# A change to a kernel

A Trainium2 kernel in Tile. Each change is traced through the code before it is run; then its result is given, and at the end why.

## The inputs

The reference program's inputs, by name, type and shape:

~~~text
x: float32 [16, 64, 256]
ctx_768: float32 [16, 1024, 192]
L0_xattn_Wq: float32 [256, 256]
L0_xattn_bq: float32 [256]
L0_xattn_Wk: float32 [256, 192]
L0_xattn_bk: float32 [256]
L0_xattn_Wv: float32 [256, 192]
L0_xattn_bv: float32 [256]
L0_attn_w_qkv: float32 [256, 768]
L0_attn_ln_w: float32 [256]
L0_attn_w_proj: float32 [256, 256]
L0_ffn_gate_w: float32 [8, 256]
L0_ffn_w1: float32 [8, 256, 704]
L0_ffn_w2: float32 [8, 704, 256]
L0_ffn_w3: float32 [8, 256, 704]
L0_ffn_sw1: float32 [256, 384]
L0_ffn_sw2: float32 [384, 256]
L0_ffn_sw3: float32 [256, 384]
L1_xattn_Wq: float32 [256, 256]
L1_xattn_bq: float32 [256]
L1_xattn_Wkv: float32 [512, 192]
L1_xattn_bkv: float32 [512]
L1_xattn_Wo: float32 [256, 256]
L1_xattn_bo: float32 [256]
L1_attn_attention_mask: int32 [4, 512]
L1_attn_ln_attn_g: float32 [256]
L1_attn_ln_attn_b: float32 [256]
L1_attn_Wq: float32 [256, 256]
L1_attn_bq: float32 [256]
L1_attn_Wk: float32 [256, 256]
L1_attn_bk: float32 [256]
L1_attn_Wv: float32 [256, 256]
L1_attn_bv: float32 [256]
L1_attn_ln_conv_g: float32 [256]
L1_attn_ln_conv_b: float32 [256]
L1_attn_conv_w: float32 [256, 64, 4]
L1_attn_conv_b: float32 [256]
L1_attn_ln_boom_g: float32 [256]
L1_attn_ln_boom_b: float32 [256]
L1_attn_Wb: float32 [1024, 256]
L1_attn_bb: float32 [1024]
L1_attn_Wu: float32 [256, 1024]
L1_attn_bu: float32 [256]
L1_ffn_router_W: float32 [256, 8]
L1_ffn_router_b: float32 [8]
L1_ffn_W1: float32 [8, 256, 1024]
L1_ffn_b1: float32 [8, 1024]
L1_ffn_W2: float32 [8, 1024, 256]
L1_ffn_b2: float32 [8, 256]
L2_xattn_Wq: float32 [256, 512]
L2_xattn_Wk: float32 [192, 512]
L2_xattn_Wv: float32 [192, 512]
L2_xattn_Wo: float32 [512, 256]
L2_xattn_bo: float32 [256]
L2_attn_theta_log: float32 [128]
L2_attn_nu_log: float32 [128]
L2_attn_gamma_log: float32 [128]
L2_attn_B_re: float32 [128, 256]
L2_attn_B_im: float32 [128, 256]
L2_attn_C_re: float32 [256, 128]
L2_attn_C_im: float32 [256, 128]
L2_attn_D: float32 [256]
L2_ffn_Wg: float32 [256, 8]
L2_ffn_bg: float32 [8]
L2_ffn_W1: float32 [8, 256, 1024]
L2_ffn_W2: float32 [8, 256, 1024]
L2_ffn_W3: float32 [8, 1024, 256]
L3_xattn_Wq: float32 [256, 512]
L3_xattn_Wk: float32 [192, 512]
L3_xattn_Wv: float32 [192, 512]
L3_xattn_Wo: float32 [512, 256]
L3_xattn_bo: float32 [256]
L3_attn_in_proj_w: float32 [256, 1024]
L3_attn_conv_w: float32 [512, 1, 3]
L3_attn_conv_b: float32 [512]
L3_attn_x_proj_w: float32 [512, 544]
L3_attn_dt_proj_w: float32 [512, 512]
L3_attn_dt_proj_b: float32 [512]
L3_attn_out_proj_w: float32 [512, 256]
L3_attn_A_log: float32 [512, 16]
L3_attn_D_param: float32 [512]
L3_ffn_k0: bool [512, 1024]
L3_ffn_k1: bool [1024, 1024]
L3_ffn_k2: bool [1024, 256]
L3_ffn_s0: float32 []
L3_ffn_s1: float32 []
L3_ffn_s2: float32 []
~~~

## The kernel

This version passes the check below. Parts that the changes do not touch are left out, as marked.

~~~python
from contextlib import ExitStack, nullcontext
from types import SimpleNamespace
import numpy as np
import concourse.bass as bass
import concourse.tile as tile
from concourse import mybir
from concourse.masks import make_causal_mask, make_identity, make_upper_triangular
F32 = mybir.dt.float32
I32 = mybir.dt.int32
U8 = mybir.dt.uint8
AF = mybir.ActivationFunctionType
ALU = mybir.AluOpType
# ... lines 13 to 15 left out
T = B * S
NT = T // 128
KEYS, CD = 1024, 192
HC = CD // 2
NK = KEYS // 128
E = 8
# ... lines 22 to 34 left out
class Net:
    def __init__(self, tc, a):
# ... lines 37 to 42 left out
        self.routed = None
# ... lines 44 to 49 left out
    def mm(self, out, pairs):
        for n, (lhsT, rhs) in enumerate(pairs):
# ... lines 52 to 54 left out
    def warm(self, out, n):
        for _ in range(n):
# ... lines 57 to 68 left out
    def add_to_x(self, i, ps):
        self.nc.vector.tensor_tensor(
            self.xs[:, i, :], self.xs[:, i, :], ps, ALU.add
        )
    def col(self, name, n=0, rows=128):
        at = VEC_AT[name] + n
        return self.vecs[:rows, at : at + 1]
# ... lines 76 to 79 left out
    def pack(self, ahead=True):
# ... lines 81 to 83 left out
        if ahead:
# ... lines 85 to 89 left out
    def carve(self, rows, *shape):
        n = int(np.prod(shape))
        v = self.ring_tile[:rows, self.ring_at : self.ring_at + n]
# ... lines 93 to 96 left out
        elif len(shape) == 3:
# ... lines 98 to 127 left out
    def norm(self, src, eps, out, put):
        nc = self.nc
        for i in range(NT):
# ... lines 131 to 144 left out
    def norm_x(self):
        self.htok = self.act.tile([128, NT, D], F32, tag="htok", name="htok")
        self.hT = self.act.tile([128, 2, T], F32, tag="hT", name="hT")
        self.norm(
            self.xs, 1e-5, lambda i: self.htok[:, i, :],
            lambda i, ps: self.evict(self.hT[:, :, i * 128 : (i + 1) * 128], ps),
        )
    def more_ctx(self, pool):
        for _ in range(2):
# ... lines 154 to 157 left out
            self.ctxT.append(cT)
            self.ctx.append(ck)
# ... lines 160 to 210 left out
    def pack_L0_room(self):
        self.slot()
        rooms = []
        for _ in range(3):
# ... lines 215 to 220 left out
            rooms.append((qs, kT, self.carve(128, D), qk, p16, [p16T[:, j] for j in range(2)]))
        return rooms
    def L0_first(self):
        nc = self.nc
        wq, wk, wv = self.pack(ahead=False)
# ... lines 226 to 231 left out
        def fetch(i):
            got = [self.fetch_ctx(2 * i + par, tokens=False) for par in range(2)]
            for par, (_, ck) in enumerate(got):
                nc.sync.dma_start(ck, self.a["ctx"][2 * i + par])
            return got
        with self.tc.manual_schedule(engines={mybir.EngineType.PE}):
# ... lines 238 to 247 left out
            for half in range(2):
                cols = bass.ts(half, 512)
                for ch in range(2):
                    rows = HC + ch
                    ps = self.misc([rows, 512])
                    self.mm(ps, [(wk[:, o, ch * HC : ch * HC + rows], qT[:, o, cols]) for o in range(2)])
                    self.evict(qp[:rows, ch, cols], ps)
# ... lines 255 to 300 left out
            for n in range(NT + 2):
                got = (n, *scores(n)) if n < NT else None
# ... lines 303 to 327 left out
            while attn.go():
                next(shared, None)
            for _ in shared:
# ... lines 331 to 355 left out
    ):
# ... lines 357 to 367 left out
        def normalized(i):
            if i < 2:
                self.carry(i, self.lp.tile([128, 4, D], F32, tag="p", bufs=2, name="p"))
            else:
                self.carry(i, tag="o", bufs=1)
            mv, rs = self.norm_tile(self.xs[:, i, :], 1e-5)
            o = self.lp.tile([128, D], F32, tag="o", bufs=1, name="o")
            nc.vector.tensor_scalar(o, self.xs[:, i, :], mv[:, 0:1], rs, ALU.subtract, ALU.mult)
            nc.gpsimd.tensor_tensor(self.xs[:, i, :], self.xs[:, i, :], bo, ALU.add)
            hT[i] = self.lp.tile([128, 2, 128], F32, tag="hT", bufs=2, name="hT")
            self.evict(hT[i], self.transposed(o, 0 if i else warm))
        def queries(i):
            ps = large([128, 4, 128])
            for m in range(4):
                self.mm(
                    ps[:, m, :], [(wq[:, c, m * 128 : (m + 1) * 128], hT[i][:, c, :]) for c in range(2)],
                )
            qT = self.lp.tile([128, 4, 128], F32, tag="qT", bufs=1, name="qT")
            nc.vector.tensor_scalar(qT, ps, 64**-0.5, None, ALU.mult)
            qpT[i] = qT, [
                [self.lp.tile([128, 8, S], F32, tag=f"qp{n}", bufs=3, name=f"qp{n}") for _ in range(2)]
                for n in range(2)
            ]
        def with_keys(i, n):
            qT, qp = qpT[i]
            ps = [large([128, 4, 2, S]) for _ in range(2)]
            for hp in range(4):
                for r in range(2):
                    rows = slice(64 * r, 64 * r + 64)
                    self.mm(
                        ps[r][:, hp].rearrange("p b q -> p (b q)"),
                        [(wkT[rows, hp, 128 * n : 128 * n + 128], qT[rows, hp, :])],
# ... lines 400 to 405 left out
        def scores(i, par, g, sums, ctx, between):
            qp = qpT[i][1]
            sc = [self.lps.tile([128, KEYS], F32, tag="sc", bufs=2, name="sc") for _ in range(2)]
            for n in range(2):
                if n and between is not None:
                    with_keys(*between)
                for u in range(2):
                    h = 4 * g + 2 * u
                    for kh in range(2):
                        rows = slice(64 * kh, 64 * kh + 64) if n else slice(0, 128)
                        at = slice(KEYS, KEYS + 512) if n else bass.ts(kh, 512)
                        nc.tensor.matmul(
                            sc[u][:, bass.ts(kh, 512)],
                            qp[n][par][rows, h : h + 2, :].rearrange("p h q -> p (h q)"), ctx[0][rows, at],
# ... lines 420 to 455 left out
        def shares(sums):
# ... lines 457 to 459 left out
            for par in range(2):
                for r in range(2):
                    rows = slice(64 * r, 64 * r + 64)
                    self.mm(
                        pr[32 * r : 32 * r + 4, par, :], [(r8[rows, 4 * par : 4 * par + 4], self.ident[rows, rows])]
# ... lines 465 to 473 left out
        def values(onT):
            ps = [self.misc([128, 2, 128]) for _ in range(2)]
            for n in range(2):
                for hp in range(4):
                    for r in range(2):
                        rows = slice(64 * r, 64 * r + 64)
                        w, x = (
                            (wv0[:, 2 * hp + r, :], onT[0][:, 2 * hp + r]) if n else
                            (wv1[rows, hp, :], onT[1][rows, hp])
                        )
                        nc.tensor.matmul(
                            ps[hp // 2][rows, hp % 2, :], w, x.rearrange("p b q -> p (b q)"),
# ... lines 486 to 494 left out
        with self.tc.manual_schedule(engines={mybir.EngineType.PE}):
            first()
            normalized(0)
            queries(0)
# ... lines 499 to 501 left out
            steps = [(i, par, g) for i in range(NT) for par in range(2) for g in range(2)]
            one = tile = None
            for k in range(len(steps) + 2):
# ... lines 505 to 518 left out
                if one is not None:
                    pT = self.lp.tile([128, NK, 2, 128], F32, tag="pT", bufs=1, name="pT")
                    keys_first(one["p"][0], pT[:, :, 0, :])
# ... lines 522 to 524 left out
                if one is not None:
                    keys_first(one["p"][1], pT[:, :, 1, :])
# ... lines 527 to 529 left out
                if now is not None:
                    between = (i + 1, g) if par and i + 1 < NT else None
# ... lines 532 to 535 left out
                if one is not None:
                    averages(one["x"], pT, one["ctx"][1], one["onT"])
# ... lines 538 to 540 left out
                if one is not None and one["x"][1:] == (1, 1):
                    tile = one
                if now is not None and (par, g) == (0, 1):
                    if i + 2 < NT:
                        normalized(i + 2)
                    if i + 1 < NT:
                        queries(i + 1)
                one = now
# ... lines 549 to 564 left out
    def causal_attention(self, wqkv, wproj):
        nc = self.nc
        s = SimpleNamespace(ready=0, next=0, turned=0, work=[], behind=[])
# ... lines 568 to 575 left out
        self.routed = self.route_setup(2)
        def normalized(i, o):
            x = self.xs[:, i, :]
# ... lines 579 to 581 left out
        def tile(i):
            if not rooms:
                rooms.extend(self.pack(ahead=False))
# ... lines 585 to 606 left out
            for _ in range(3):
# ... lines 608 to 620 left out
            sc = [self.lps.tile([128, 2, 512], F32, tag="sc", bufs=2, name="sc") for _ in range(2)]
            for c in range(2):
                for b in range(2):
                    for j in range(4):
                        rows = slice(32 * j, 32 * j + 32)
                        at = (2 * c + b) * S
                        self.mm(
                            sc[j // 2][:, j % 2, at : at + S],
                            [(qs[rows, c, b].rearrange("p h q -> p (h q)"), kT[rows, c, b * S : (b + 1) * S])],
# ... lines 630 to 643 left out
            for _ in range(3):
# ... lines 645 to 666 left out
            for c in range(2):
                for par in range(2):
                    rows = slice(64 * par, 64 * par + 64)
                    for j in range(4):
                        n = 4 * c + j
                        nc.tensor.matmul(
                            o[32 * j : 32 * j + 32, par, c * 128 : c * 128 + 128],
                            v[rows, 32 * n : 32 * n + 32], p16T[j // 2][rows, 2 * (j % 2) + c, :], start=True, stop=True,
# ... lines 675 to 690 left out
            yield
            yield
            po = self.misc([128, D])
            self.mm(po, [(yT[:, c].rearrange("p r q -> p (r q)"), wproj[:, c, :]) for c in range(2)])
            self.add_to_x(i, po)
            if i % 2:
                s.behind.append(routing(i // 2))
            yield
        def routing(g):
            if not g:
                self.htok = self.act.tile([128, NT, D], F32, tag="htok", name="htok")
                self.hT = self.act.tile([128, 2, T], F32, tag="hT", name="hT")
            for t in range(2):
                i = 2 * g + t
                normalized(i, self.htok[:, i, :])
                self.keep_row(i)
            for _ in range(2):
                yield
            for t in range(2):
                i = 2 * g + t
                cols = slice(i * 128, (i + 1) * 128)
                self.evict(self.hT[:, :, cols], self.transposed(self.htok[:, i, :], (6, 5, 6, 5, 0, 0, 0, 8)[i]))
                yield
            ps = self.misc([128, 2, E])
            for t in range(2):
                cols = slice((2 * g + t) * 128, (2 * g + t + 1) * 128)
                self.mm(ps[:, t, :], [(self.hT[:, c, cols], self.gate_w[:, c, :]) for c in range(2)])
            s.turned = g + 1
            for _ in self.route(self.routed, ps, 2 * g, warm=((12, 2), (11, 0), (2, 4), (6, 0))[g]):
                yield
                yield
        def go():
            if len(s.work) < 3 and s.next < s.ready:
                s.work.append(tile(s.next))
                s.next += 1
            for w in list(s.work):
                if next(w, s) is s:
                    s.work.remove(w)
            if s.behind and next(s.behind[0], s) is s:
                s.behind.pop(0)
            return s.work or s.next < NT or s.behind
        s.go = go
        return s
    def pack_L1_xattn(self):
        self.slot()
        return tuple(self.load(f"L1x_{n}") for n in ("WqT", "K", "V", "Wo")) + (self.load_row("L1x_bo"),)
    def L1_xattn(self):
        nc = self.nc
        wq, wk, wv, wo, bo = self.pack()
        sel, own = self.pair_masks()
        sels = [self.lp.tile([40, 2, 128], F32, name=f"sels{n}") for n in range(2)]
        rTs = [self.lp.tile([40, 2, S], F32, name=f"rT{n}") for n in range(2)]
        for t in sels + rTs:
            nc.gpsimd.memset(t, 0.0)
        for h in range(2):
            nc.sync.dma_start(sels[0][32 * h : 32 * h + 8], sel[:, h])
            for half in range(2):
                at = 64 * half
                nc.sync.dma_start(sels[1][32 * h : 32 * h + 8, :, at : at + 64], sel[:, h, :, 64 - at : 128 - at])
        bias = self.lp.tile([128, D], F32, name="bias")
        def biases():
            bv = self.lp.tile([128, 2, 128], F32, name="bv")
            for c in range(2):
                nc.vector.tensor_scalar(bv[:, c, :], self.ones, self.col("L1x_bv", c), None, ALU.mult)
            ps = self.misc([128, D])
            self.mm(ps, [(bv[:, c, :], wo[:, c, :]) for c in range(2)] + [(self.ones[:1, :], bo)])
# ... lines 757 to 763 stand in the diff
            nc.gpsimd.tensor_tensor(self.xs[:, i, :], self.xs[:, i, :], bias, ALU.add)
            yield
            hT = self.lp.tile([128, 2, 128], F32, tag="hT", bufs=2, name="hT")
            self.evict(hT, self.transposed(o, 0 if i else 18))
            yield
            ps = self.misc([128, 2, 128])
            for m in range(2):
                self.mm(ps[:, m, :], [(wq[:, c, m * 128 : (m + 1) * 128], hT[:, c, :]) for c in range(2)])
            qs[i] = [self.lp.tile([128, 2, 2, 2, S], F32, tag=f"qs{n}", bufs=3, name=f"qs{n}") for n in range(2)]
            for m in range(2):
                for h in range(2):
                    nc.vector.tensor_scalar(
                        qs[i][0][:, m, :, h, :], ps[:, m, :].rearrange("p (b s) -> p b s", s=S),
                        self.col("L1x_bq", m), self.pair4[:, h : h + 1], ALU.add, ALU.mult,
                    )
            for r in range(2):
                nc.sync.dma_start(qs[i][1][64 * r : 64 * r + 64], qs[i][0][64 - 64 * r : 128 - 64 * r])
            yield
        kv = {}
        def keys_values(b):
            cT, _ = self.fetch_cut_ctx(b, tokens=False)
            kT = self.lp.tile([128, 2, KEYS], F32, tag="kT", bufs=2, name="kT")
            v = self.lp.tile([128, NK, D], F32, tag="v", bufs=2, name="v")
            kv[b] = kT, v
            def half(kh):
                return slice(64 * kh, 64 * kh + 64)
            def keys(o):
                cols = slice(o * 128, (o + 1) * 128)
                ps = [self.misc([128, 512]) for _ in range(2)]
                for kh in range(2):
                    nc.tensor.matmul(ps[kh], wk[:, kh, cols], cT[:, bass.ts(kh, 512)], start=True, stop=False)
                for kh in range(2):
                    nc.tensor.matmul(
                        ps[kh], wk[half(kh), 2, cols], cT[half(kh), KEYS : KEYS + 512], start=False, stop=True
                    )
                nc.vector.tensor_scalar(kT[:, o, :512], ps[0], self.col("L1x_bk", o), None, ALU.add)
                nc.scalar.activation(kT[:, o, 512:], ps[1], AF.Identity, bias=self.col("L1x_bk2", o))
            def values(s):
                ps = [self.misc([128, 2, D]) for _ in range(2)]
                for u in range(2):
                    at = (2 * s + u) * 128
                    for kh in range(2):
                        nc.tensor.matmul(
                            ps[kh][:, u, :], cT[:, 512 * kh + at : 512 * kh + at + 128], wv[:, 0, :],
                            start=u == 0, stop=False,
                        )
                for u in range(2):
                    at = (2 * s + u) * 128
                    for kh in range(2):
                        nc.tensor.matmul(
                            ps[kh][:, u, :], cT[half(kh), KEYS + at : KEYS + at + 128], wv[half(kh), 1, :],
                            start=False, stop=u == 1,
                        )
                for kh in range(2):
                    self.evict(v[:, 4 * kh + 2 * s : 4 * kh + 2 * s + 2, :], ps[kh])
            return [lambda: keys(0), lambda: values(0), lambda: keys(1), lambda: values(1)]
        def scores(b, g, sums):
            kT = kv[b][0]
            sc = [self.lps.tile([128, KEYS], F32, tag="sc", bufs=2, name="sc") for _ in range(2)]
            c = g // 2
            for kh in range(2):
                at = bass.ts(kh, 512)
                for u in range(2):
                    j = (2 * g + u + 2 * kh) % 4
                    rows = slice(32 * j, 32 * j + 32)
                    self.mm(
                        sc[u][:, at],
                        [(qs[b // 2][kh][rows, c, b % 2].rearrange("p h q -> p (h q)"), kT[rows, c, at])],
                    )
            return [self.exp_rows(sc[u], sums[:, 2 * g + u : 2 * g + u + 1]) for u in range(2)]
        def averages(b, g, pT, o):
            v = kv[b][1]
            for t in range(NK):
                for u in range(2):
                    n = 2 * g + u
                    j = (n + 2 * t) % 4
                    nc.tensor.matmul(
                        o[32 * j : 32 * j + 32, t % 2, n // 4, :], v[:, t, 32 * n : 32 * n + 32], pT[u][:, t, :],
                        start=t < 2, stop=t >= NK - 2,
                    )
        def shares(sums, par, rT):
            r8 = self.lp.tile([128, 8], F32, tag="r8", bufs=2, name="r8")
            nc.vector.reciprocal(r8, sums)
            pr = self.misc([40, S])
            for h in range(2):
                rows = slice(64 * h, 64 * h + 64)
                self.mm(pr[32 * h : 32 * h + 8, :], [(r8[rows, :], self.ident[rows, rows])])
            for h in range(2):
                nc.scalar.copy(rT[32 * h : 32 * h + 8, par, :], pr[32 * h : 32 * h + 8, :])
        def own_columns(o, ym, par):
            y = ym[:, :, :, par, :]
            nc.vector.tensor_scalar(y, o[:, :, :, :S], own[:, 0:1], None, ALU.mult)
            nc.vector.scalar_tensor_tensor(y, o[:, :, :, S:], own[:, 1:2], y, ALU.mult, ALU.add)
        def weigh(ym, rT):
            ps = self.misc([128, 2, 2, 2, S])
            for e in range(2):
                for c in range(2):
                    self.mm(ps[:, e, c].rearrange("p b q -> p (b q)"), [(sels[e][:, c, :], rT.rearrange("n b q -> n (b q)"))])
            nc.vector.tensor_tensor(ym, ym, ps, ALU.mult)
        def project(i, yT):
            po = self.misc([128, D])
            self.mm(po, [(yT[:, e, c].rearrange("p b q -> p (b q)"), wo[:, 2 * e + c, :]) for e in range(2) for c in range(2)])
# ... lines 866 to 879 stand in the diff
                now, pT = None, []
                if held is not None:
                    hb, hg, p, hs = held
                    for u in range(2):
                        pT.append(self.keys_first(p[u]))
                if k < len(steps):
                    b, g = steps[k]
                    if not g:
                        sums = self.lp.tile([128, 8], F32, tag="sums", bufs=3, name="sums")
                        more = keys_values(b + 1) if b + 1 < B else None
                    if not k:
                        more.pop(0)()
                    now = (b, g, scores(b, g, sums), sums)
                for piece in work.pop((k, "early"), ()):
                    piece()
                if k < len(steps):
                    if more:
                        more.pop(0)()
                    if not b:
# ... lines 899 to 906 stand in the diff
                        o = self.lps.tile([128, 2, 2, 128], F32, tag="o", bufs=1, name="o")
                    averages(hb, hg, pT, o)
                for piece in work.pop((k, "late"), ()):
                    piece()
                if held is not None and hg == 3:
                    i, par = hb // 2, hb % 2
                    if not par:
                        ym = self.lp.tile([128, 2, 2, 2, S], F32, tag="ym", bufs=2, name="ym")
                    own_columns(o, ym, par)
                    work[k + 1, "early"] = [lambda hs=hs, par=par, rT=rTs[i % 2]: shares(hs, par, rT)]
                    if par:
                        work[k + 2, "early"] = [lambda ym=ym, rT=rTs[i % 2]: weigh(ym, rT)]
                        work[k + 3, "late"] = [lambda i=i, ym=ym: project(i, ym)]
                held = now
        del self.room_t
    def gate_logits(self, w, row=None):
        ps = self.misc([128, NT, E])
        for i in range(NT):
            self.mm(
                ps[:, i, :],
                [(self.hT[:, c, i * 128 : (i + 1) * 128], w[:, c, :]) for c in range(2)]
                + ([] if row is None else [(self.ones[:1, :], row)]),
            )
        return ps
    def gate(self, name, n=NT):
        return (self.sb or self.lp).tile([128, n, E], F32, bufs=self.gate_bufs, name=name)
    def over_experts(self, x, op, name, out=None):
        n = x.shape[1]
        r = (self.sb or self.lp).tile([128, n], F32, bufs=self.gate_bufs, name=name) if out is None else out
        self.nc.vector.tensor_reduce(r, x, AX.X, op)
        return r, r.unsqueeze(2).to_broadcast([128, n, E])
    def gate_softmax(self, ps):
        nc = self.nc
        n = ps.shape[1]
        _, mx = self.over_experts(ps, ALU.max, "g_mx")
        p = self.gate("g_p", n)
        nc.vector.tensor_tensor(p, ps, mx, ALU.subtract)
        nc.scalar.activation(p, p, AF.Exp)
        r, _ = self.over_experts(p, ALU.add, "g_sum")
        nc.vector.reciprocal(r, r)
        nc.vector.tensor_tensor(p, p, r.unsqueeze(2).to_broadcast([128, n, E]), ALU.mult)
        return p
    def first_largest(self, x, name, m=None):
        nc = self.nc
        n = x.shape[1]
        _, mx = self.over_experts(x, ALU.max, f"{name}_mx")
        m = self.gate(f"{name}_m", n) if m is None else m
        nc.vector.tensor_tensor(m, x, mx, ALU.is_equal)
        nc.vector.tensor_tensor(m, m, self.down8.unsqueeze(1).to_broadcast([128, n, E]), ALU.mult)
        _, at = self.over_experts(m, ALU.max, f"{name}_at")
        nc.vector.tensor_tensor(m, m, at, ALU.is_equal)
        return m
    def two_largest(self, x, m1=None, m2=None):
        nc = self.nc
        n = x.shape[1]
        m1 = self.first_largest(x, "t1", m1)
        rest = self.gate("t_rest", n)
        nc.vector.scalar_tensor_tensor(rest, m1, -3e38, x, ALU.mult, ALU.add)
        m2 = self.first_largest(rest, "t2", m2)
        both = self.gate("t_both", n)
        nc.vector.tensor_tensor(both, m1, m2, ALU.add)
        return (m1, m2), both
    def route_setup(self, k):
        r = SimpleNamespace()
        t = self.routes.tile([128, 3, NT, E], F32, tag="route", name="route")
        r.masks, r.place = [t[:, n] for n in range(k)], t[:, 2]
        g = self.act.tile([128, 2, NT], F32, tag="route_g", name="route_g")
        r.gates = [g[:, n] for n in range(k)]
        at = self.act.tile([128, 2, NT], I32, tag="route_at", name="route_at")
        r.at = [at[:, n] for n in range(k)]
# ... lines 977 to 979 left out
        if self.routed is None:
# ... lines 981 to 988 left out
    def route(self, r, logits, first, weighed=None, among_chosen=False, warm=(0, 0)):
# ... lines 990 to 995 left out
        if len(masks) == 2:
            _, both = self.two_largest(p, *masks)
# ... lines 998 to 1004 left out
        at = pool.tile([128, k, n], F32, bufs=self.gate_bufs, name="s_at")
        for m, to in zip(masks, (at[:, x] for x in range(k))):
# ... lines 1007 to 1016 left out
        for x in range(k):
            for i in range(n):
# ... lines 1019 to 1024 left out
                which.append((w, c))
# ... lines 1026 to 1033 left out
        if among_chosen:
            _, mx = self.over_experts(p, ALU.max, "g_mx")
# ... lines 1036 to 1039 left out
            g, _ = self.over_experts(w, ALU.add, "g_sum")
# ... lines 1041 to 1043 left out
        for x, m in enumerate(masks):
            g = self.gate("g_of", n) if weighed is None else weighed
            nc.vector.tensor_tensor(g, p, m, ALU.mult)
            self.over_experts(g, ALU.add, "", r.gates[x][:, tiles])
    def L0_weights(self, j, own=""):
        return self.gathered("wa" + own, self.a["L0f_w13"], self.rows[j], j), self.gathered("wb" + own, self.a["L0f_w2r"], self.rows[j], j)
    def shared_part(self, k):
# ... lines 1051 to 1054 left out
        for m in range(3):
            at = slice(m * 128, m * 128 + 128)
            ps = self.lps.tile([128, 2, CHUNK], F32, tag=self.tag, bufs=self.tag_bufs, name="gu")
            for u, w in enumerate((w1, w3)):
# ... lines 1059 to 1068 left out
    def L0_ffn(self):
# ... lines 1070 to 1072 left out
        with self.tc.manual_schedule(engines={mybir.EngineType.PE}):
            experts, part = self.block_experts(self.routed, L0_BLOCKS), self.shared_part(NC - 1)
            next(experts)
            for _ in range(2):
                next(part)
            next(experts, None)
            for _ in part:
                pass
        self.start_pack(self.at)
        def block(j, hb, w13, w2):
# ... lines 1083 to 1086 left out
            for m2 in range(3):
                ps = self.lps.tile([128, 4, 128], F32, tag="gu", bufs=4, name="gu")
                parts = (2 * m2, 2 * m2 + 1, 5 + 2 * m2, 6 + 2 * m2) if m2 < 2 else (4, 9, 10)
                for n, m in enumerate(parts):
# ... lines 1091 to 1105 left out
    def ranks(self, mask, seen, place, warm):
        nc = self.nc
        n = mask.shape[1]
        ahead = self.gate("ahead", n)
        for i in range(n):
            nc.vector.tensor_copy(ahead[:, i, :], seen) if not i else nc.vector.tensor_tensor(
                ahead[:, i, :], ahead[:, i - 1, :], mask[:, i - 1, :], ALU.add
            )
        nc.vector.tensor_tensor(seen, ahead[:, n - 1, :], mask[:, n - 1, :], ALU.add)
        def flat(x):
            return x.rearrange("p i e -> p (i e)")
        def rank():
# ... lines 1118 to 1120 left out
            self.mm(flat(ps), [(self.upto, flat(mask)), (self.ones, flat(ahead))])
            nc.vector.tensor_tensor(place, ps, mask, ALU.mult)
        return rank
    def block_experts(self, r, n_blocks, later=False, warm=0):
# ... lines 1125 to 1136 left out
        nc.vector.tensor_copy(n, end[:1, E - 1 :])
        self.n_blocks = nc.values_load(n, min_val=0, max_val=n_blocks, skip_runtime_bounds_check_because="counted")
        shape = [128, n_blocks, E]
        past = self.act.tile(shape, F32, tag="htok", name="past")
        nc.vector.tensor_tensor(
            past, self.steps[:, :n_blocks].unsqueeze(2).to_broadcast(shape),
            end.unsqueeze(1).to_broadcast(shape), ALU.is_ge,
        )
        of = self.lp.tile([128, n_blocks], F32, name="of")
        nc.vector.tensor_reduce(of, past, AX.X, ALU.add)
        nc.vector.tensor_scalar(of, of, E - 1.0, 128.0, ALU.min, ALU.mult)
        rows = self.routes.tile([128, n_blocks], I32, tag="rows", name="rows")
        nc.vector.tensor_scalar(rows, of, self.lane, None, ALU.add)
        self.rows = [rows] * n_blocks
        yield
        nc.vector.tensor_tensor(past, past, end.unsqueeze(1).to_broadcast(shape), ALU.mult)
        at = self.lp.tile([128, n_blocks], F32, name="at_block")
        nc.vector.tensor_reduce(at, past, AX.X, ALU.max)
        nc.vector.tensor_tensor(at, self.steps[:, :n_blocks], at, ALU.subtract)
        nc.vector.tensor_scalar(at, at, T / 128 - 1.0, None, ALU.min)
        nc.vector.scalar_tensor_tensor(at, of, T / 128 / 128, at, ALU.mult, ALU.add)
        nc.vector.tensor_scalar(at, at, self.lane, None, ALU.is_equal)
        ps = self.misc([128, n_blocks])
        self.mm(ps, [(r.table, at[: E * T // 128])])
        tokens = self.routes.tile([128, n_blocks], I32, tag="tokens", name="tokens")
        nc.vector.tensor_copy(tokens, ps)
        first = self.lp.tile([128, E], F32, name="first")
        nc.vector.tensor_tensor(first, end, nb, ALU.subtract)
        nc.vector.tensor_scalar(first, first, 128.0, 1.0, ALU.mult, ALU.subtract)
        self.tokens = tokens
        if later:
            rows = self.routes.tile([128, n_blocks], I32, name="rows_later")
            behind = self.lp.tile([128, n_blocks], F32, name="behind")
            nc.vector.scalar_tensor_tensor(behind, at, 0.0, of, ALU.mult, ALU.add)
            nc.vector.tensor_scalar(rows, behind, self.lane, None, ALU.add)
            self.rows[1:] = [rows] * (n_blocks - 1)
        for m, to in zip(r.masks, r.at):
            t = self.gate("back_t")
            nc.vector.tensor_tensor(t, r.place, first.unsqueeze(1).to_broadcast([128, NT, E]), ALU.add)
            nc.vector.tensor_tensor(t, t, m, ALU.mult)
            slot, _ = self.over_experts(t, ALU.add, "back_r")
            nc.vector.tensor_copy(to, slot)
    def some_blocks(self, block, weights, few, most):
        zero = self.lp.tile([128, D], F32, tag="yb", bufs=3, name="zero")
        self.nc.gpsimd.memset(zero, 0.0)
        self.nc.sync.dma_start(
            self.ys[few * 128 : most * 128].rearrange("(n p) d -> p n d", p=128),
            zero.unsqueeze(1).to_broadcast([128, most - few, D]),
        )
        def tokens(j, own=""):
            return self.gathered("hb" + own, self.hs, self.tokens, j)
        with self.tc.manual_schedule(engines={mybir.EngineType.Pool}):
            ws = [weights(0)]
            hbs = [tokens(j) for j in range(3)]
            ws += [weights(j) for j in range(1, 3)]
        for j in range(few):
            w = ws[j] if j < 3 else weights(j)
            block(j, hbs[j] if j < 3 else tokens(j), *w)
        with self.tc.If(self.n_blocks > few):
            for j in range(few, most):
                w = weights(j, "_few")
                block(j, tokens(j, "_few"), *w)
    def gathered(self, tag, src, at, j):
        w = self.lp.tile([128, src.shape[-1]], F32, tag=tag, bufs=1 if tag.endswith("_few") else 3, name=tag[:2])
        self.gather_rows(w, src, at[:, j : j + 1])
        return w
# ... lines 1203 to 1216 stand in the diff
        return dT
    def block_out(self, j, po):
        yb = self.lp.tile([128, D], F32, tag="yb", bufs=3, name="yb")
        self.nc.scalar.copy(yb, po)
        self.nc.scalar.dma_start(self.ys[j * 128 : (j + 1) * 128, :], yb)
    def L1_weights(self, j, own=""):
        return self.gathered("wa" + own, self.a["L1f_W1b"], self.rows[j], j), self.gathered("wb" + own, self.a["L1f_W2r"], self.rows[j], j)
    def L1_ffn(self):
        nc = self.nc
        def block(j, hb, w, w2):
            w1, b1, w2 = (
                w[:, : 2 * 1024].rearrange("p (c f) -> p c f", f=1024), w[:, 2 * 1024 :],
                w2.rearrange("p (m f) -> p m f", f=D),
            )
            dT = self.block_tokens(hb, 0 if j else 4)
            hid = self.lp.tile([128, 8, 128], F32, tag="hid", bufs=2, name="hid")
            for m4 in range(2):
                ph = self.lps.tile([128, 4, 128], F32, tag="h", bufs=3, name="ph")
                for u in range(4):
                    m = m4 * 4 + u
                    self.mm(ph[:, u, :], [(w1[:, c, m * 128 : (m + 1) * 128], dT[:, c, :]) for c in range(2)])
                for u in range(4):
                    m = m4 * 4 + u
                    if m % 2:
                        nc.vector.tensor_scalar(hid[:, m, :], ph[:, u, :], b1[:, m : m + 1], 0.0, ALU.add, ALU.max)
                    else:
                        nc.scalar.activation(hid[:, m, :], ph[:, u, :], AF.Relu, bias=b1[:, m : m + 1])
            po = self.lps.tile([128, D], F32, tag="o", bufs=2, name="po")
            self.mm(po, [(hid[:, m, :], w2[:, m, :]) for m in range(8)])
            self.block_out(j, po)
        self.some_blocks(block, self.L1_weights, L1_FEW, L1_BLOCKS)
    def pack_L2_expert(self, e):
        self.slot()
        return self.load("L2f_W1", e), self.load("L2f_W2", e), self.load("L2f_W3", e)
    def L2_ffn(self):
        nc = self.nc
        self.routed = r = self.route_setup(2)
        for _ in self.route(r, self.logits, 0, among_chosen=True, warm=(15, 15)):
            pass
        ps = self.misc([128, E, 2])
        cols = self.ident[:S, :S].rearrange("p (e n) -> p e n", e=E)[:, :, :2]
        nc.tensor.matmul(ps, r.table, cols, start=True, stop=True)
        tokens = self.lp.tile([128, E, 2], I32, name="tokens")
        nc.vector.tensor_copy(tokens, ps)
        first = self.lp.tile([128, E], F32, name="first")
        nc.vector.tensor_scalar(first, self.steps[:, :E], float(CAP), 1.0, ALU.mult, ALU.subtract)
        late = self.gate("late")
        nc.vector.tensor_scalar(late, r.place, float(CAP), None, ALU.is_gt)
        for k, m in enumerate(r.masks):
            t = self.gate("l2_t")
            nc.vector.tensor_tensor(t, late, m, ALU.mult)
            out, _ = self.over_experts(t, ALU.add, f"l2_late{k}")
            nc.vector.tensor_tensor(t, r.place, first.unsqueeze(1).to_broadcast([128, NT, E]), ALU.add)
            nc.vector.tensor_tensor(t, t, m, ALU.mult)
            slot, _ = self.over_experts(t, ALU.add, f"l2_slot{k}")
            inside = self.lp.tile([128, NT], F32, name=f"l2_in{k}")
            nc.vector.tensor_scalar(inside, out, -1.0, 1.0, ALU.mult, ALU.add)
            nc.vector.tensor_tensor(inside, inside, slot, ALU.mult)
            nc.vector.scalar_tensor_tensor(r.at[k], out, float(E * CAP), inside, ALU.mult, ALU.add)
        self.zeros(self.ys[E * CAP : E * CAP + 1])
        for e in range(E):
            w1, w2, w3 = self.pack()
            if e == 3:
                self.early = [
                    self.act.tile([128, 4, 512], F32, tag=tag, name=name)
                    for tag, name in (("htok", "w_xT"), ("hT", "w_dt"))
                ]
                for w, n in zip(self.early, ("xT", "dt")):
                    nc.sync.dma_start(w, self.a[f"L3a_{n}"])
            dT = self.lp.tile([128, 2, CAP], F32, tag="dT", bufs=2, name="dT")
            for v, (s0, n) in enumerate(L2_CUTS):
# ... lines 1288 to 1295 left out
            for m in range(8):
                ps = self.lps.tile([128, 2, CAP], F32, tag="gu", bufs=2, name="gu")
                for u, wu in enumerate((w1, w2)):
# ... lines 1299 to 1326 left out
    def L1_attn(self):
        nc = self.nc
        (cv, *qkv), ((wb, wu, bu), (rw, rb), b2) = self.pack(), self.pack(ahead=False)
        self.lps_close()
        routed, self.gate_bufs = self.route_setup(1), 4
# ... lines 1332 to 1356 left out
        def affine(x, to, g, b, warm=0):
# ... lines 1358 to 1372 left out
        def part(p):
            x = self.xs[:, 2 * p : 2 * p + 2, :]
# ... lines 1375 to 1400 left out
            for m, name in zip(qkv, "qkv"):
                ps = self.misc([128, 2, CHUNK])
                got.append(features(p, name))
# ... lines 1404 to 1458 left out
        def routing(first):
# ... lines 1460 to 1466 left out
            gates = self.gate(f"gates{first}", 4)
            for piece, _ in enumerate(self.route(routed, ps, first, gates, warm=(6, 12) if first else (0, 0))):
                if first and not piece:
                    experts = self.block_experts(routed, L1_BLOCKS, True, 15)
                    next(experts)
                yield
            if first:
                next(experts, None)
            yield
            gTs = []
            for t in range(4):
                pg = self.misc([E, 128])
                nc.tensor.transpose(pg, gates[:, t, :], self.ident)
                gTs.append(self.lp.tile([E, 128], F32, tag="gT", bufs=4, name="gT"))
# ... lines 1481 to 1487 left out
        turns = "0010130134013004314101340301301403101341041134031434234323424242455555"
        with self.tc.manual_schedule(engines={mybir.EngineType.PE}):
            parts = [part(0), part(1), routing(0), part(2), part(3), routing(4)]
            for p in turns:
                next(parts[int(p)])
        self.start_pack(self.at)
        self.routed, self.gate_bufs = routed, 1
# ... lines 1495 to 1501 left out
    def L2_xattn_attn(self):
        with self.tc.manual_schedule(engines={mybir.EngineType.PE}):
# ... lines 1504 to 1508 left out
    def recurrence(self):
        nc = self.nc
        s = SimpleNamespace(ready=0, next=0, work=None)
        w = []
        ex = self.lp.tile([128, 4], F32, name="ex")
        at = VEC_AT["L2a_logs"]
# ... lines 1515 to 1536 left out
        self.htok = self.act.tile([128, NT, D], F32, tag="htok", name="htok")
        self.hT = self.act.tile([128, 2, T], F32, tag="hT", name="hT")
        self.logits = self.act.tile([128, NT, E], F32, name="logits")
# ... lines 1540 to 1561 left out
        def chunk(k):
            if not w:
                w.extend(self.pack(ahead=False))
            br, bi, cr, ci, dd = w
            os = []
            for t in range(2):
                x = self.xs[:, 2 * k + t, :]
                mv, rs = self.norm_tile(x, 1e-5)
                os.append(self.lp.tile([128, D], F32, tag="os", bufs=2, name="os"))
# ... lines 1571 to 1573 left out
            for t in range(2):
                self.evict(hT[:, :, t * 128 : (t + 1) * 128], self.transposed(os[t], 10 if k == NC - 1 and t else 0))
                x = self.xs[:, 2 * k + t, :]
# ... lines 1577 to 1581 left out
            for n, m in enumerate((br, bi)):
# ... lines 1583 to 1586 left out
                bu.append(u)
# ... lines 1588 to 1607 left out
            for _ in range(2):
# ... lines 1609 to 1617 left out
            for i in tiles:
                x = self.xs[:, i, :]
# ... lines 1620 to 1623 left out
            for i in tiles:
                self.evict(
                    self.hT[:, :, i * 128 : (i + 1) * 128], self.transposed(self.htok[:, i, :], 9 if i == NT - 2 else 0)
# ... lines 1627 to 1629 left out
            for t, i in enumerate(tiles):
# ... lines 1631 to 1636 left out
        def go(place=0):
            if place == 3:
                return
            if s.work is None and s.next < NC and s.ready >= 2 * s.next + 2:
                s.work = chunk(s.next)
                s.next += 1
            if s.work is not None and next(s.work, s) is s:
                s.work = None
            return s.work is not None or s.next < NC
# ... lines 1646 to 1654 left out
    def fetch_L3_ffn(self, room):
        got = []
        for (name, f), to in zip((("L3f_k0", 1024), ("L3f_k1", 1024), ("L3f_k2", D)), room):
# ... lines 1658 to 1660 left out
            got.append(v)
        return got
    def L3(self, ctx_pool):
        tc, nc = self.tc, self.nc
        with ExitStack() as stack:
# ... lines 1666 to 1671 left out
            stack.enter_context(tc.manual_schedule(engines={mybir.EngineType.PE}))
# ... lines 1673 to 1686 left out
            for i in range(0, NT, 2):
                while ssm.done < i + 2:
                    ssm.go(hurry=2)
                for n, share in enumerate(dense(i, 2)):
                    if i or n > 1:
                        ssm.go(share, hurry=2)
    def state_space(self):
# ... lines 1694 to 1699 left out
        at = VEC_AT["L3a_A"]
# ... lines 1701 to 1715 left out
        def first():
            w.extend(self.pack(ahead=False))
# ... lines 1718 to 1723 left out
        def weights():
            for n, to in zip(("in", "bc", "out"), (w[0], w[2], w[3])):
# ... lines 1726 to 1729 left out
        def prepare(k):
            win, wdt, wbc, *_ = w
            ug = ugs[k % 2]
            os = []
            for t in range(2):
                x = self.xs[:, 2 * k + t, :]
                mv, rs = self.norm_tile(x, 1e-5)
                os.append(self.sb.tile([128, D], F32, tag="os", bufs=2, name="os"))
# ... lines 1738 to 1782 left out
            nc.scalar.activation(e, e, AF.Ln, bias=self.one)
# ... lines 1784 to 1789 left out
        def fetch(k, c, jp):
            got = []
            for j in range(2):
# ... lines 1793 to 1797 left out
                got.append(rep)
            return got
        def items(k):
# ... lines 1801 to 1813 left out
            for at, (c, jp) in enumerate(slots):
# ... lines 1815 to 1818 left out
                for half in range(2):
                    for j in range(2):
                        das.append(das.pop(0))
# ... lines 1822 to 1866 left out
        def go(share=1.0, hurry=1):
            for _ in range(hurry):
                if s.prep is None and s.prepared < NC and s.ready >= 2 * s.prepared + 2 and s.prepared <= s.done // 2 + 1:
                    s.prep = prepare(s.prepared)
                got = None if s.prep is None else next(s.prep, s)
# ... lines 1872 to 1881 left out
            while s.work is not None and s.credit >= 1:
                s.credit -= 1
                if next(s.work, s) is s:
# ... lines 1885 to 1892 left out
    def dense_setup(self):
# ... lines 1894 to 1921 left out
        def dense(first, tiles):
            hT = self.lp.tile([128, 2, CHUNK], F32, tag="hT", bufs=1, name="hT")
            for t in range(tiles):
                x = self.xs[:, first + t, :]
# ... lines 1926 to 1930 left out
            def layer(name, w, x, chunks, k):
                r = self.lp.tile([128, 8, CHUNK], F32, tag=name, bufs=1, name=name)
                for m in range(8):
# ... lines 1934 to 1936 left out
                    if m % 2 or chunks > 2:
                        next(others, None)
# ... lines 1939 to 1942 left out
            for t in range(tiles):
# ... lines 1944 to 1946 left out
                nc.vector.scalar_tensor_tensor(
                    self.xs[:, i, :], po, sc[:, 2:3], self.xs[:, i, :], ALU.mult, ALU.add
                )
                nc.sync.dma_start(out[:, i, :], self.xs[:, i, :])
                yield 1.0
        return dense
    def constants(self, pool):
# ... lines 1954 to 1960 left out
        self.one = self.ones[:, :1]
# ... lines 1962 to 1978 left out
        self.row = pool.tile([128, NT], F32, name="row")
        nc.gpsimd.iota(
            self.row, pattern=[[128, NT]], base=1, channel_multiplier=1, allow_small_or_imprecise_dtypes=True
# ... lines 1982 to 2003 left out
    def run(self, layers):
# ... lines 2005 to 2016 left out
        self.loaded, self.at, self.ctx_n = {}, 0, 0
# ... lines 2018 to 2033 left out
        with (
            tc.tile_pool(name="const", bufs=1) as const,
# ... lines 2036 to 2039 left out
        ):
# ... lines 2041 to 2044 left out
            self.xs = const.tile([128, NT, D], F32, name="xs")
            for i in (slice(0, 1), slice(1, 4), slice(4, NT)):
                nc.sync.dma_start(self.xs[:, i, :], a["x"][:, i, :])
# ... lines 2048 to 2074 left out
def arrange(i):
# ... lines 2076 to 2093 left out
        at = slice(64 * (g % 2), 64 * (g % 2) + 64)
# ... lines 2095 to 2109 left out
    out = {
# ... lines 2111 to 2113 left out
        "vecs": np.concatenate([vec[n] for n, _ in VECS], 1),
# ... lines 2115 to 2176 left out
~~~

## The check

Each version is built for the chip and then run in the instruction-level simulator with its race detector on. The run must end, and the outputs must be finite and agree with the reference within bounds. A version can fail by a data race, a semaphore race, a deadlock, NaN or inf, wrong values, a read of memory that it has not written, or a refusal by the build. The simulator fills memory that was never written with NaN and refuses most reads of bytes that still belong to an earlier tile. Tile gives a tile its slot at its first write; tiles of one tag take their slots in the order in which the code first writes them, while other ready work may be reordered; a deadlock over slots is found when the kernel is built.

## Change 1, to the kernel above

~~~diff
--- before.py
+++ after.py
@@ -757,7 +757,9 @@
             nc.scalar.copy(bias, ps)
         qs = {}
         def queries(i):
-            self.carry(i)
+            add = self.asked(i)
+            yield
+            add()
             mv, rs = self.norm_tile(self.xs[:, i, :], 1e-5)
             o = self.lp.tile([128, D], F32, tag="o", bufs=2, name="o")
             nc.vector.tensor_scalar(o, self.xs[:, i, :], mv[:, 0:1], rs, ALU.subtract, ALU.mult)
@@ -866,14 +868,21 @@
             self.add_to_x(i, po)
         self.room_t = self.misc
         with self.tc.manual_schedule(engines={mybir.EngineType.PE, mybir.EngineType.DVE}):
+            turns = [queries(i) for i in range(3)]
+            next(turns[0])
+            pieces = keys_values(0)
+            pieces[0]()
+            pieces[1]()
             biases()
-            for piece, turn in zip(keys_values(0), (None, *[queries(0)] * 3)):
-                piece()
-                if turn is not None:
-                    next(turn)
-        with self.tc.manual_schedule(engines={mybir.EngineType.PE}):
+            next(turns[0])
+            next(turns[1])
+            pieces[2]()
+            next(turns[0])
+            next(turns[0])
+            pieces[3]()
+            next(turns[2])
             held, work = None, {}
-            one, two = queries(1), queries(2)
+            _, one, two = turns
             ahead = (one,), (one, two), (one, two), (two,)
             steps = [(b, g) for b in range(B) for g in range(4)]
             for k in range(len(steps) + 4):
@@ -899,8 +908,9 @@
                         for turn in ahead[g]:
                             next(turn)
                     elif b % 2 == 0 and g < 3 and b // 2 + 2 < NT:
-                        if not g:
-                            ahead = queries(b // 2 + 2)
+                        next(ahead)
+                    elif b % 2 and g == 3 and b // 2 + 3 < NT:
+                        ahead = queries(b // 2 + 3)
                         next(ahead)
                 if held is not None:
                     if not hg:
@@ -1203,14 +1213,21 @@
     def gather_rows(self, out, src, at):
         return self.nc.gpsimd.indirect_dma_start(out, None, src, bass.IndirectOffsetOnAxis(ap=at, axis=0))
     def carry(self, i, room=None, tag="back", bufs=4):
+        self.asked(i, room, tag, bufs)()
+    def asked(self, i, room=None, tag="back", bufs=4):
         if self.routed is None:
-            return
-        for n, (at, g) in enumerate(zip(self.routed.at, self.routed.gates)):
+            return lambda: None
+        rows = []
+        for n, at in enumerate(self.routed.at):
             y = self.lp.tile([128, D], F32, tag=tag, bufs=bufs, name="back") if room is None else room[:, n, :]
             self.gather_rows(y, self.ys, at[:, i : i + 1])
-            self.nc.vector.scalar_tensor_tensor(
-                self.xs[:, i, :], y, g[:, i : i + 1], self.xs[:, i, :], ALU.mult, ALU.add
-            )
+            rows.append(y)
+        def add():
+            for y, g in zip(rows, self.routed.gates):
+                self.nc.vector.scalar_tensor_tensor(
+                    self.xs[:, i, :], y, g[:, i : i + 1], self.xs[:, i, :], ALU.mult, ALU.add
+                )
+        return add
     def block_tokens(self, hb, warm=0):
         dT = self.lp.tile([128, 2, 128], F32, tag="dT", bufs=2, name="dT")
         self.evict(dT, self.transposed(hb, warm))
~~~

### Trace

1. The hunks in order.
 - `queries(i)`: `self.carry(i)` becomes `add = self.asked(i)`, a `yield`, then `add()`. Tag "back" is touched, and the yield count goes from 3 to 4.
 - Prologue: `turns` holds three generators. The order of `pieces`, `biases()` and turns changes under a manual order of PE and DVE. misc PSUM, kT, v, bias, hT and qs are touched.
 - `_, one, two = turns` replaces fresh generators.
 - Main loop: `queries(b // 2 + 3)` is created at b odd, g == 3, and `next(ahead)` runs at b even, g < 3.
 - `carry` now calls `asked(...)()`. All gathers come first, then all adds.

2. Yields. `queries` stops after the gathers, after the bias add to xs, after the hT eviction, and after the qs copies. Generator 0 is advanced once at the start, once after `biases()`, and twice around `pieces[2]()`, four in all, so `qs[0]` exists before `scores(0, 0, ...)`. Generator 1 gets one in the prologue and then g=0,1,2 of b=0: four. Generator 2 gets one and then g=1,2,3: four. `qs[1]` is first needed at b=2, and `qs[2]` at b=4.

3. Later trips. T = B·S and `ym` holds two batch entries per token tile of 128, so b//2 names the tile. At b=1, g=3, `b // 2 + 3` = 3: `queries(3)` is made and stopped after its gathers. At b=2, g=0,1,2 the condition `b // 2 + 2 < NT` asks about 3, and the three advances finish it, before b=6 reads `qs[3]`. A middle trip: b=5, g=3 makes 5, and b=6 advances 5. At the end, b = 2(NT-3)-1 is odd and gives b//2 + 3 = NT-4+3 = NT-1, the last tile. Then b = 2(NT-3) gives b//2+2 = NT-1, advanced three times. Two more in b, both tests name NT and nothing runs. No exhausted generator is advanced, and the tuple `ahead` is never passed to `next`: b=0 takes the first branch, and b=1 either does nothing or replaces it.

4. Slots of "back", bufs=4. `causal_attention` sets `self.routed = self.route_setup(2)`, so each `asked` takes two slots. Tile 0 takes slots 0,1. Tile 1 takes 2,3 after `add()` of 0 is written. Tile 2 takes 0,1, free once add 0 has read them. Tile 3 asks at b=1, g=3, after add 1 at b=0, g=0, and gets 2,3. Tile 4 at b=3, g=3 gets 0,1 after add 2 at b=0, g=1. Each wait points to an earlier add, whose own gather is earlier still. No cycle.

5. Question: `self.carry(i, tag="o", bufs=1)` in the attention with `normalized`. Could two gathers written before either add jam one slot? If its routed state has two masks, y0 and y1 share one slot. Gather y1 waits for the release of y0, which waits for add 0. Add 0 needs only gather y0 and xs, and is written before add 1. Does any fixed order put add 0 behind gather y1? They are on different engines (DVE and Pool), and that function opens `manual_schedule(engines={mybir.EngineType.PE})` only. Slots are given at the first write, and ready work may pass a blocked one. So the chain is gather y0, add 0, gather y1, add 1, then the `o` tile of the same tag. Add 1 follows add 0 through xs anyway. The suspicion yields a wait, not a cycle; it would bite only if work were placed strictly in written order. With one mask (`route_setup(1)`) the question does not arise. Which layers call that function is left out.

6. For i < 2 there, `room` is `[128, 4, D]` and `room[:, n, :]` takes n = 0 and 1. The two gathers write disjoint rows of one live tile, and the adds read them afterwards. This closes.

7. Bias. `nc.gpsimd.tensor_tensor(self.xs..., bias, ALU.add)` lies after the first two yields' boundary, in the second advance. For generator 0 that comes after `biases()`, which ends with `nc.scalar.copy(bias, ps)`. Before that, only gathers run. The write precedes every read.

8. Manual order of the prologue. DVE in written order: the kT eviction of `keys(0)`, whatever part of `values(0)` falls on DVE, two bv products, add 0, the norm, `o`, `keys(1)`'s eviction, possibly hT, the qs products, then `values(1)`. PE in written order: keys(0), values(0), the bias matmuls, keys(1), the transpose, the queries, values(1). Does PE wait on something DVE holds behind it? The bias matmul needs bv, behind the eviction of values(0), whose matmuls are already earlier on PE. keys(1) needs a misc slot, released by evictions of earlier work. The transpose needs `o`, behind add 0, which needs only gather 0 on Pool. Every edge points backwards in the text. The misc count is left out, but each piece asks for at most two, as it did before the change.

9. Pool. Gathers and the bias add share it, and Pool has no manual order here. The gather of tile 2 waits for add 0, and add 0 waits on nothing queued behind that gather. The gather writes the fresh "back" tile and reads `self.ys`, written through `block_out` and the zero DMA in the earlier layer. The index `at` was copied in `block_experts` before. The ordering of these DMAs needs completion waits, since by the Trainium skill's DMA page neither queue nor engine orders two DMAs. Here Tile derives the waits from the tracked accesses, and no critical section is opened.

10. Late binding. `add` reads `self.routed.gates` when called. Within `L1_xattn` no printed line changes `self.routed`; the next `route_setup` is in `L1_attn`. All adds run before the loop ends. `rows` and `gates` have equal length k, so `zip` drops nothing. `y` and `g` are bound inside each call, so no loop-variable mistake arises.

11. Other tags: qs bufs=3. `qs[3]` is first written at b=2, g=2 and takes the slot of `qs[0]`, whose readers at b=0,1 are already written. The half-swap DMA into `qs[i][1]` is unchanged. hT and `o` with bufs=2 follow tiles 0,1,2 in order. xs of tile i receives its adds and bias before `project(i)` is written. No new tag, operand form or space appears.

12. Weighing. The riskiest access is the second gather into tag "o" with one slot, closed by the add being on DVE with only PE held to written order. Next is the early gather of tile 2 into slots 0,1, closed by `add()` of tile 0 being earlier. Counts of advances match at the start, middle and end. The forecast is a pass, with some risk of a slot deadlock left.

Verdict before the run: it passes the check (chance of passing: 83 in 100).

### Result

The version passed the check. It also gave the right result on a Trainium2 chip.

## Why change 1 passed

A near version read memory that it had not written, or went out of bounds:

~~~text
RuntimeError: Attempt to read data for sbuf tensor bias_4110 (id: 654) accessed memory that's potentially conflicting with
  - hid1_3563 (line 1095, 
~~~

From that version to this one:

~~~diff
--- before.py
+++ after.py
@@ -874,9 +874,9 @@
             pieces[0]()
             pieces[1]()
+            biases()
             next(turns[0])
             next(turns[1])
             pieces[2]()
             next(turns[0])
-            biases()
             next(turns[0])
             pieces[3]()
~~~

The place most easily broken is the first read of `bias`. The second advance of `turns[0]` runs `nc.gpsimd.tensor_tensor(self.xs[:, i, :], self.xs[:, i, :], bias, ALU.add)`. In this version `biases()`, ending in `nc.scalar.copy(bias, ps)`, stands directly before that advance. The copy is therefore traced first and the add depends on it.

The near version made the second and third advances of `turns[0]` before `biases()`. The add of tile 0 was then traced with no earlier write of `bias`, so there was no write for it to depend on. Its message names a read of sbuf tensor `bias_4110` whose bytes may conflict with `hid1_3563`, a tile from an earlier layer, likely a hidden tile of the L0 feed-forward. The message does not print the reading instruction; the Pool add is the likely one, being the printed reader of `bias`.

The deciding rule is that for most reads a tile must be written before the read in traced order; the check's stated rules and the message give that most reads of bytes that still belong to an earlier tile are refused. The kernel before the change met it too: it called `biases()` before the loop that advanced `queries(0)`.

The early gathers do not touch `bias`; only the add after the new `yield` must follow `biases()`.

The trace in hindsight. The pass was forecast for a sound reason: step 7 closes the risk that the near version met, by placing `nc.scalar.copy(bias, ps)` before the second advance.

Step 7 is false in "after the first two yields' boundary": the bias add lies after the first yield and before the second. Step 2 is false in "twice around `pieces[2]()`": both advances follow it.

Steps 1 and 8 also miss a change: the diff removes the second `with self.tc.manual_schedule(engines={mybir.EngineType.PE}):`, so the main loop now stands under the manual order of PE and DVE as well, and step 8 examines that order for the prologue alone. The pass settles that the loop builds under it.

Step 12 calls the second gather into tag "o" "The riskiest access"; the near run shows the order of `biases()` was the place that broke.

Step 5 rested on builder behaviour and left-out callers; the pass settles that no slot deadlock arises. Step 10's "the next `route_setup` is in `L1_attn`" and step 8's misc count rested on left-out lines.

To carry over. When a change splits generators into more yields and reorders their advances against a setup call, list for each advance which shared tile it reads, and check that the call writing that tile (here `biases()`) is traced before the first such advance.
